# A change to a kernel

A Trainium2 kernel in raw Bass. Each change is traced through the code before it is run; then its result is given, and at the end why.

## The inputs

From the reference program:

~~~python
kernel_name = 'mk_vit_tower_cls_d1_tok_img1024_r4_30b0de'
~~~

The reference program's inputs, by name, type and shape:

~~~text
x: float32 [64, 3, 96, 96]
cls_tok: float32 [1, 1, 256]
L0_tok_W_lin: float32 [256, 768]
L0_tok_b_lin: float32 [256]
L0_tok_class_token: float32 [1, 1, 256]
L0_tok_position_embeddings: float32 [1, 37, 256]
L0_attn_W_up: float32 [256, 1024]
L0_attn_conv_w: float32 [4, 512]
L0_attn_conv_b: float32 [512]
L0_attn_Wq: float32 [128, 4, 4]
L0_attn_Wk: float32 [128, 4, 4]
L0_attn_Wv: float32 [128, 4, 4]
L0_attn_W_ig: float32 [1536, 4]
L0_attn_b_ig: float32 [4]
L0_attn_W_fg: float32 [1536, 4]
L0_attn_b_fg: float32 [4]
L0_attn_norm_w: float32 [512]
L0_attn_skip: float32 [512]
L0_attn_W_down: float32 [512, 256]
L0_ffn_gate_w: float32 [256, 32]
L0_ffn_shared_gate_w: float32 [256, 512]
L0_ffn_shared_up_w: float32 [256, 512]
L0_ffn_shared_down_w: float32 [512, 256]
L0_ffn_routed_gate_w: float32 [32, 256, 512]
L0_ffn_routed_up_w: float32 [32, 256, 512]
L0_ffn_routed_down_w: float32 [32, 512, 256]
~~~

## The kernel

This version passes the check below. Parts that the changes do not touch are left out, as marked.

~~~python
from contextlib import ExitStack
from collections import namedtuple
import numpy as np
import concourse.bass as bass
from concourse import mybir
B, C, HW, P = 64, 3, 96, 16
HP = HW // P
N = HP * HP
S = N + 2
F = C * P * P
D = 256
INNER, NH, PH, PD = 512, 4, 128, 4
TAPS = 4
I = 512
E = 32
T = B * S
GS = 8
G = B // GS
GT = GS * S
TS = 3
R = TS * S
NT = -(-GS // TS)
TILES = G * NT
SHORT = GT - (NT - 1) * R
KF, KD, KI = F // 128, D // 128, INNER // 128
SLOT = 128
EXTRA = (T - 1) // (SLOT + 1)
DW = D + 4
WCOLS = 2 * KD * I + KI * D
# ... lines 30 to 36 left out
def height(j):
    return SHORT if j == NT - 1 else R
def columns(j):
    return slice(j * R, j * R + height(j))
PAIRS = [(slice(0, 2), R), (slice(2, NT), SHORT)]
def groups_phase(nc, block, patches, w_lin, pos, cols, w_up, conv, chan, wq, wk, wv, wvt, w_gates, b_gates,
# ... lines 43 to 45 left out
    fb, ab, mb = banks[0:2], banks[2:6], banks[6:8]
    with ExitStack() as ctx:
        def sb(name, shape, dt=f32):
            return ctx.enter_context(nc.sbuf_tensor(name, shape, dt))
        def sem(name):
            return ctx.enter_context(nc.semaphore(name))
# ... lines 52 to 58 left out
        xn = sb("xn", [R, NT, D])
        xn_hi = sb("xn_hi", [128, KD, GT], f32r)
        xn_lo = sb("xn_lo", [128, KD, GT], f32r)
# ... lines 62 to 64 left out
        h_rows = sb("h_rows", [R, 2, NT, D])
# ... lines 66 to 76 left out
        sd_w = sb("sd_w", [128, KI, D])
# ... lines 78 to 98 left out
        g_mix = sb("g_mix", [R, NT, 2 * NH])
        gl = sb("gl", [R, NT, 2 * NH])
        fabs = sb("fabs", [R, NT, NH])
        fexp = sb("fexp", [R, NT, NH])
        fln = sb("fln", [R, NT, NH])
        logf = sb("logf", [R, NT, NH])
        fsum = sb("fsum", [R, NT, NH])
        a_gate = sb("a_gate", [R, AT])
        top_gate = sb("top_gate", [AT, R])
        top_parts = sb("top_parts", [AT, R], f32r)
        cw = sb("cw", [R, NT, NH, R])
        m_d = sb("m_d", [R, NT, NH])
        exp_md = sb("exp_md", [R, NT, NH])
        norm = sb("norm", [R, NT, NH])
        norm2 = sb("norm2", [R, NT, NH])
        o = sb("o", [R, NT, NH, 128])
        stats_h = sb("stats_h", [R, NT, NH, 6])
        mv_h = sb("mv_h", [R, NT, NH, 2])
        var_h = sb("var_h", [R, NT, NH])
        rstd_h = sb("rstd_h", [R, NT, NH])
        square_h = sb("square_h", [R, NT, NH])
        hst = sb("hst", [128, KI, GT])
        att_t = sb("att_t", [128, KD, GT])
        h2 = sb("h2", [R, 2, NT, D])
        stats2 = sb("stats2", [R, NT, 6])
        mv2 = sb("mv2", [R, NT, 2])
        rstd2 = sb("rstd2", [R, NT])
        xn2 = sb("xn2", [R, NT, D])
        xn2_hi = sb("xn2_hi", [128, KD, GT], f32r)
        xn2_lo = sb("xn2_lo", [128, KD, GT], f32r)
        logits = sb("logits", [R, NT, E])
        top = sb("top", [R, NT, 8])
        top_i = sb("top_i", [R, NT, 8], u32)
        top_f = sb("top_f", [R, NT])
        tanh_s = sb("tanh_s", [R, NT])
        score = sb("score", [R, NT])
# ... lines 135 to 141 stand in the diff
        late = sb("late", [R, NT])
        spot_f = sb("spot_f", [R, NT])
        chosen = sb("chosen", [R, E])
        blank = act_t[:, 0, 0:DW]
        unlisted = act_t[:, 1, 0:EXTRA].bitcast(mybir.dt.int32)
        def within(buffer, pattern, at, shape):
            flat = buffer[:].rearrange(pattern)
            names = "abc"[:len(shape)]
            sizes = {c: n for c, n in zip(names[:-1], shape[:-1])}
            size = int(np.prod(shape))
            return flat[:, at:at + size].rearrange(f"p ({' '.join(names)}) -> p {' '.join(names)}", **sizes)
        up_raw = within(xm, "p a k s t -> p (a k s t)", 0, [KD, 2 * INNER])
        route_raw = within(silu_g, "p k n -> p (k n)", 0, [KD, E])
        q_raw = within(q_t, "p h j t -> p (h j t)", 0, [KI, 128])
        k_raw = within(q_t, "p h j t -> p (h j t)", KI * 128, [KI, 128])
        v_raw = within(att_t, "p k n -> p (k n)", 0, [KI, 128])
        g_raw = within(att_t, "p k n -> p (k n)", KI * 128, [3, KI, 2 * NH])
        up_t = x_act[:, 1].rearrange("p k n -> p (k n)")[:, 0:KI * D].rearrange("p (k d) -> p k d", k=KI)
        pick_raw = o[0:AT].rearrange("p j h d -> p (j h d)")[:, 0:NT * NH * R].rearrange("p (g t) -> p g t", t=R)
        s_w_emb = sem("s_w_emb")
        s_w_front = sem("s_w_front")
        s_w_att = sem("s_w_att")
        s_w_ffn = sem("s_w_ffn")
        s_const = sem("s_const")
        s_prep_mm = sem("s_prep_mm")
        s_prep = sem("s_prep")
        s_patch = sem("s_patch")
        s_emb_mm = sem("s_emb_mm")
        s_ht = sem("s_ht")
        s_h_mm = sem("s_h_mm")
        s_hrows = sem("s_hrows")
        s_st1 = sem("s_st1")
        s_mv1 = sem("s_mv1")
        s_ve1 = sem("s_ve1")
        s_rstd1 = sem("s_rstd1")
        s_xn = sem("s_xn")
# ... lines 178 to 220 left out
        s_sq = sem("s_sq")
        s_last = sem("s_last")
        s_hn = sem("s_hn")
        s_hn_act = sem("s_hn_act")
        s_skip = sem("s_skip")
        s_hnt_mm = sem("s_hnt_mm")
        s_hmix = sem("s_hmix")
        s_hst = sem("s_hst")
        s_wd_mm = sem("s_wd_mm")
        s_att = sem("s_att")
        s_at_mm = sem("s_at_mm")
        s_h2 = sem("s_h2")
        s_st2 = sem("s_st2")
        s_mv2 = sem("s_mv2")
        s_ve2 = sem("s_ve2")
        s_rstd2 = sem("s_rstd2")
        s_xn2 = sem("s_xn2")
        s_xn2t_mm = sem("s_xn2t_mm")
        s_xn2t = sem("s_xn2t")
        s_xn2l = sem("s_xn2l")
        s_rt_mm = sem("s_rt_mm")
        s_lgt = sem("s_lgt")
        s_top = sem("s_top")
        s_topi = sem("s_topi")
        s_hot = sem("s_hot")
        s_ts = sem("s_ts")
        s_score = sem("s_score")
        s_xs = sem("s_xs")
        s_xs_out = sort.s_xs_out
        s_rank_mm = sem("s_rank_mm")
        s_own = sem("s_own")
        s_spot = sem("s_spot")
        s_past = sem("s_past")
        s_id = sort.s_id
        s_blank = sem("s_blank")
        s_zone = sem("s_zone")
# ... lines 257 to 264 stand in the diff
        sort.borrow(cw, o)
        CONV = KI * (TAPS - 1)
        CONSTS = 12 + 2 * TS
        def wait(eng, semaphore, value):
            if value > 0:
                eng.wait_ge(semaphore, value)
        def pipeline(eng, step):
            def group(g):
                return Group(g, g % 2) if 0 <= g < G else None
            for n in range(G):
                step(group(n), group(n - 1), group(n - 2), group(n - 3))
        near, next_last, last = (Group(n, n % 2) for n in range(G - 3, G))
        def rank_bank(m):
            return {G - 2: fb[0], G - 1: ab[0]}.get(m.n, mb[1])
        def xn2_banks(m):
            return fb if m.n >= G - 2 else mb
        def by_act(n):
            return (NT - 1) * NH * n
        def by_dve(n):
            return n
        @block.sync
        def _(sp):
            sp.dma_start(lin_w[:], w_lin).then_inc(s_w_emb, 16)
            def load_patches(f):
                wait(sp, s_emb_mm, KD * f.n)
                src = patches[f.n:f.n + 1].rearrange("g p (k n) -> p (g k) n", k=KF)
                sp.dma_start(patch[:], src).then_inc(s_patch, 16)
            load_patches(Group(0, 0))
            for dst, src in [(pos_t, pos), (col_t, cols)]:
                sp.dma_start(dst[:], src).then_inc(s_w_emb, 16)
            for dst, src in [(up_raw, w_up), (conv_t[:], conv), (chan_t[:], chan)]:
                sp.dma_start(dst, src).then_inc(s_w_front, 16)
            def clear_zones():
                sp.wait_ge(s_blank, 4)
                for zone, row in [(dram.x_zone, D), (dram.b_zone, DW)]:
                    sp.dma_start(zone.rearrange("(e p) d -> p e d", p=SLOT),
                                 blank[:, 0:row].unsqueeze(1).broadcast_to([SLOT, E, row])).then_inc(s_zone, 16)
                sp.dma_start(dram.listed.rearrange("(p k) o -> p (k o)", p=SLOT), unlisted).then_inc(s_zone, 16)
            def xs_out(m):
                sp.wait_ge(s_xs, NT * m.n + NT)
                for b, (tiles, rows) in enumerate(PAIRS):
                    at = m.n * GT + 2 * b * R
                    dst = dram.xs[at:at + rows * (tiles.stop - tiles.start), :]
                    sp.dma_start(dst.rearrange("(j p) d -> p j d", p=rows), xs_rows[0:rows, tiles, :]).then_inc(s_xs_out, 16)
            def base_out(m):
                sp.wait_ge(s_base, 2 * m.n + 2)
                for b, (tiles, rows) in enumerate(PAIRS):
                    at = m.n * GT + 2 * b * R
                    dst = dram.base[at:at + rows * (tiles.stop - tiles.start), :]
                    sp.dma_start(dst.rearrange("(j p) d -> p j d", p=rows), base_rows[0:rows, tiles, 0:D]).then_inc(s_base_out, 16)
# ... lines 315 to 323 left out
            xs_out(near)
            base_out(near)
# ... lines 326 to 337 left out
        def _(pool):
# ... lines 339 to 372 left out
            pool.memset(base_rows[:, :, D:], 0.0).then_inc(s_blank, 1)
            pool.wait_ge(s_blank, 3)
            pool.memset(blank[:, D:D + 1].bitcast(mybir.dt.int32), NOWHERE).then_inc(s_blank, 1)
# ... lines 376 to 386 left out
            def rstd_h_of(a, j):
                pool.wait_ge(s_varh, NT * a.n + j + 1)
                n = height(j)
# ... lines 390 to 398 left out
            def number(m):
                wait(pool, s_base_out, 32 * m.n)
                wait(pool, sort.s_b_put, 16 * NT * m.n)
                pool.tensor_copy(base_rows[:, :, D:D + 1].bitcast(mybir.dt.int32),
# ... lines 403 to 415 left out
            step(None, last, next_last, near)
# ... lines 417 to 422 left out
        def _(act):
# ... lines 424 to 428 left out
            for dst, src in [(down_w[:], w_down), (route_raw, w_route), (sgu_raw[:, 0], w_sgu[:, 0]), (sgu_raw[:, 1], w_sgu[:, 1]),
                             (sd_w[:], w_sd)]:
                act.dma_start(dst, src).then_inc(s_w_ffn, 16)
            def copy(dst, src):
                return act.activation(dst, src, ACT.Copy)
            def split_up():
                act.wait_ge(s_w_front, 3 * 16)
                for z in range(2):
                    half = slice(z * INNER, (z + 1) * INNER)
                    copy(up_hi[:, :, half], up_raw[:, :, half]).then_inc(s_split, 1)
            def split_shared():
                act.wait_ge(s_w_ffn, 5 * 16)
                for c in range(KD):
                    copy(sgu_hi[:, c, :], sgu_raw[:, c]).then_inc(s_split, 1)
                copy(route_w[:, :, 0:E], route_raw).then_inc(s_split, 1)
            def h_rows_of(f):
                for b, (tiles, rows) in enumerate(PAIRS):
                    act.wait_ge(s_h_mm, 2 * f.n + b + 1)
                    dst = h_rows[0:rows, f.p, tiles, :].rearrange("p j d -> p (j d)")
                    copy(dst, fb[b][0:rows, 0:dst.shape[-1]]).then_inc(s_hrows, 1)
            def xn_t_of(f):
                for c in range(KD):
                    act.wait_ge(s_xnt_mm, KD * f.n + c + 1)
                    copy(xn_hi[:, c, :], fb[c][:, 0:GT]).then_inc(s_xnt, 1)
            def xm_of(f, k):
# ... lines 454 to 456 left out
                act.activation(y[:, k].rearrange("p s t -> p (s t)"), fb[k % 2][:, 0:GT], ACT.Identity,
                               bias=conv_t[:, k, TAPS:TAPS + 1], scale=conv_t[:, k, TAPS - 1:TAPS])
                copy(xm[:, f.p, k].rearrange("p s t -> p (s t)"), fb[k % 2][:, 0:GT]).then_inc(s_xm, 1)
            def silu_z_of(f, k):
# ... lines 461 to 464 left out
                act.activation(silu_z[:, f.p, k, :], fb[k % 2][:, 0:GT], ACT.Silu).then_inc(s_sz, 1)
            def mixed_gates(f, bank):
# ... lines 467 to 469 left out
                copy(g_parts[:, 0:short], bank[0:R, GT:GT + short])
                copy(g_parts[0:SHORT, short:], bank[0:SHORT, GT + short:GT + 4 * NH * NT]).then_inc(s_gp, 1)
# ... lines 472 to 477 left out
            def q_of(a):
                for h in range(NH):
# ... lines 480 to 483 left out
                    act.activation(q_t[:, h, NT - 1, 2 * NH:2 * NH + SHORT], ab[h][:, full:GT], ACT.Copy,
                                   scale=float(INNER // NH) ** -0.5).then_inc(s_q, 1)
            def c_t_of(a, j):
                act.wait_ge(s_c_mm, NT * a.n + j + 1)
                n, w = height(j), height(j) + 2 * NH
                copy(c_t[0:n, j, :, 0:w],
# ... lines 490 to 498 left out
            def v_of(a, j):
                act.wait_ge(s_v_mm, NT * a.n + j + 1)
                n = height(j)
                copy(v[0:n, j, :].rearrange("p (h d) -> p h d", h=NH)[:, :, 0:LAST],
# ... lines 503 to 509 left out
            def decay(a, j):
                n = height(j)
                act.wait_ge(s_b_mm, NT * a.n + j + 1)
                for h in range(NH):
                    g = NH * j + h
                    act.activation(cw[0:n, j, h, 0:n], ab[j][0:n, h * n:(h + 1) * n], ACT.Exp,
                                   bias=a_gate[0:n, g:g + 1]).then_inc(s_dmat, 1)
            def exp_m_d(a):
                act.wait_ge(s_md, a.n + 1)
                act.activation(exp_md[:], m_d[:], ACT.Exp).then_inc(s_expmd, 1)
            def head_norm(a, j):
                n = height(j)
                act.wait_ge(s_rstdh, NT * a.n + j + 1)
                for h in range(NH):
                    act.activation(o[0:n, j, h, 0:LAST], ab[j][0:n, h * 128:h * 128 + LAST], ACT.Copy,
                                   scale=rstd_h[0:n, j, h:h + 1]).then_inc(s_hn_act, 1)
            def att_t_of(a, halves=range(KD)):
                for c in halves:
                    act.wait_ge(s_wd_mm, KD * a.n + c + 1)
                    copy(att_t[:, c, :], ab[c][:, 0:GT]).then_inc(s_att, 1)
            def xn2_t_of(m):
                for c in range(KD):
                    act.wait_ge(s_xn2t_mm, KD * m.n + c + 1)
                    copy(xn2_hi[:, c, :], xn2_banks(m)[c][:, 0:GT]).then_inc(s_xn2t, 1)
            def tanh_score(m):
                act.wait_ge(s_top, NT * m.n + NT)
                act.activation(tanh_s[:], top[:, :, 0], ACT.Tanh, scale=0.5).then_inc(s_ts, 1)
            def score_rows(m):
                act.wait_ge(s_score, m.n + 1)
                wait(act, s_xs_out, 32 * m.n)
                wait(act, sort.s_x_put, 16 * NT * m.n)
                for j in range(NT):
                    n = height(j)
                    act.activation(xs_rows[0:n, j, :], xn2[0:n, j, :], ACT.Copy,
                                   scale=score[0:n, j:j + 1]).then_inc(s_xs, 1)
            def silu_g_of(m, k):
# ... lines 546 to 555 stand in the diff
                if f: h_rows_of(f)
                if a:
                    c_t_of(a, 0)
                    c_t_of(a, 1)
                    c_t_of(a, 2)
                    if a.n == 0: mixed_gates(a, mb[0])
                    v_of(a, 0)
                    exp_f(a)
                if f: xn_t_of(f)
                if a:
                    log_f(a)
                    v_of(a, 1)
                    v_of(a, 2)
                if m: xn2_t_of(m)
                if f:
                    xm_of(f, 0)
                    xm_of(f, 1)
                    xm_of(f, 2)
                if a and a.n > 0: skip_of(a)
                if f: xm_of(f, 3)
                if a:
                    decay(a, 0)
                    decay(a, 1)
                    decay(a, 2)
                    exp_m_d(a)
                    if a.n == 0: skip_of(a)
                if m:
                    tanh_score(m)
                    silu_g_of(m, 0)
                    silu_g_of(m, 1)
                if f: silu_z_of(f, 0)
                if f and f.n != 1: x_act_of(f, 0)
                if m: silu_g_of(m, 2)
                if f: silu_z_of(f, 1)
                if m: silu_g_of(m, 3)
                if f and f.n != 1: x_act_of(f, 1)
                if m: score_rows(m)
                if a: head_norm(a, 0)
                if f: silu_z_of(f, 2)
                if a: head_norm(a, 1)
                if f: silu_z_of(f, 3)
# ... lines 597 to 603 stand in the diff
            f, a, m = last, next_last, near
            q_of(a)
            h_rows_of(f)
            c_t_of(a, 0)
            c_t_of(a, 1)
            c_t_of(a, 2)
            v_of(a, 0)
            exp_f(a)
            log_f(a)
            v_of(a, 1)
            xn_t_of(f)
            v_of(a, 2)
            xn2_t_of(m)
            decay(a, 0)
            decay(a, 1)
            xm_of(f, 0)
            decay(a, 2)
            xm_of(f, 1)
            exp_m_d(a)
            tanh_score(m)
            silu_g_of(m, 0)
            skip_of(a)
            xm_of(f, 2)
            head_norm(a, 0)
            xm_of(f, 3)
            silu_g_of(m, 1)
            head_norm(a, 1)
            silu_z_of(f, 0)
            silu_z_of(f, 1)
            silu_z_of(f, 2)
            silu_z_of(f, 3)
            silu_g_of(m, 2)
            score_rows(m)
            att_t_of(a)
# ... lines 638 to 644 stand in the diff
            c_t_of(a, 1)
            c_t_of(a, 2)
            v_of(a, 0)
            exp_f(a)
            log_f(a)
# ... lines 650 to 656 stand in the diff
            exp_m_d(a)
            tanh_score(m)
            skip_of(a)
            silu_g_of(m, 0)
            head_norm(a, 0)
            silu_g_of(m, 1)
            head_norm(a, 1)
# ... lines 664 to 672 stand in the diff
                split(0, 0)
                tanh_score(m)
                silu_g_of(m, 0)
                score_rows(m)
                silu_g_of(m, 1)
                split(0, 1)
                silu_g_of(m, 2)
# ... lines 680 to 686 stand in the diff
            dve.wait_ge(s_w_emb, 3 * 16)
            for c in range(KD):
                dve.tensor_scalar(posb[:, c, :], pos_t[:, c, 1:], col_t[:, c, 0:1], None,
                                  ALU.add).then_inc(s_prep, 1)
                dve.tensor_copy(h_t[:, c, :, 0], col_t[:, c, 2:3].broadcast_to([128, GS])).then_inc(s_prep, 1)
                dve.tensor_scalar(h_t[:, c, :, 1], pos_t[:, c, 0:1].broadcast_to([128, GS]),
                                  col_t[:, c, 1:2], None, ALU.add).then_inc(s_prep, 1)
            dve.wait_ge(s_prep, 6)
            def split_up(z):
                half = slice(z * INNER, (z + 1) * INNER)
                dve.wait_ge(s_split, z + 1)
                dve.tensor_tensor(up_lo[:, :, half], up_raw[:, :, half], up_hi[:, :, half].bitcast(f32),
                                  ALU.subtract).then_inc(s_prep, 1)
            def split_shared():
                for c in range(KD):
                    dve.wait_ge(s_split, 2 + c + 1)
                    dve.tensor_tensor(sgu_lo[:, c, :], sgu_raw[:, c], sgu_hi[:, c, :].bitcast(f32),
                                      ALU.subtract).then_inc(s_prep, 1)
                dve.wait_ge(s_split, 5)
                dve.tensor_tensor(route_w[:, :, E:], route_raw, route_w[:, :, 0:E].bitcast(f32),
                                  ALU.subtract).then_inc(s_prep, 1)
            def merge_weights():
                dve.wait_ge(s_prep_mm, 1)
                dve.tensor_copy(score_w[:].rearrange("p h d -> p (h d)"), ab[0][:, :]).then_inc(s_prep, 1)
                dve.wait_ge(s_prep_mm, 2)
                dve.tensor_copy(gx_w[:].rearrange("p h g -> p (h g)"), ab[1][:, 0:32]).then_inc(s_prep, 1)
                dve.tensor_copy(gm_w[:].rearrange("p h g -> p (h g)"), ab[1][:, 32:64]).then_inc(s_prep, 1)
                dve.wait_ge(s_prep, 11)
                dve.tensor_copy(q_t[:, :, :, 0:2 * NH], gx_w[:].unsqueeze(2).broadcast_to([128, NH, NT, 2 * NH])
                                ).then_inc(s_prep, 1)
                dve.tensor_copy(ident_r[:], ident[:]).then_inc(s_prep, 1)
            def turn_up():
                for b in range(2):
                    dve.wait_ge(s_prep_mm, 3 + b)
                    dve.tensor_copy(up_t[:, 2 * b:2 * b + 2, :].rearrange("p k d -> p (k d)"),
                                    mb[b][:, :]).then_inc(s_prep, 1)
            def mixed_gate_weights():
                dve.wait_ge(s_prep_mm, 5)
                made = mb[1][:, 0:KD * 2 * NH].rearrange("p (c g) -> p c g", c=KD)
# ... lines 726 to 748 left out
            def ln1_stats(f):
                for j in range(NT):
                    if j % 2 == 0:
                        dve.wait_ge(s_hrows, 2 * f.n + j // 2 + 1)
                    n = height(j)
                    dve.bn_stats(stats1[0:n, j, :], h_rows[0:n, f.p, j, :]).then_inc(s_st1, 1)
                for j in range(NT):
                    dve.wait_ge(s_st1, NT * f.n + j + 1)
                    n = height(j)
                    dve.bn_aggr(mv1[0:n, j, :], stats1[0:n, j, :]).then_inc(s_mv1, 1)
            def xn_of(f):
                dve.wait_ge(s_rstd1, f.n + 1)
                for j in range(NT):
                    n = height(j)
                    dve.tensor_scalar(xn[0:n, j, :], h_rows[0:n, f.p, j, :], mv1[0:n, j, 0:1], rstd1[0:n, j:j + 1],
                                      ALU.subtract, ALU.mult).then_inc(s_xn, 1)
            def xn_lo_of(f):
                for c in range(KD):
                    dve.wait_ge(s_xnt, KD * f.n + c + 1)
                    dve.tensor_tensor(xn_lo[:, c, :], fb[c][:, 0:GT], xn_hi[:, c, :].bitcast(f32),
# ... lines 769 to 818 left out
            def weigh(a, j):
                dve.wait_ge(s_dmat, NH * (NT * a.n + j + 1))
                n = height(j)
# ... lines 822 to 829 left out
            def norm_2(a, b):
                tiles, rows = PAIRS[b]
# ... lines 832 to 834 left out
                for j in range(NT)[tiles]:
                    dve.wait_ge(s_pv_mm, NT * a.n + j + 1)
                    dve.tensor_copy(norm[0:rows, j, :], ab[j][0:rows, LAST:512:128]).then_inc(s_nc, 1)
                dve.wait_ge(s_nc, NT * a.n + tiles.stop)
                these, squared = norm[0:rows, tiles], norm2[0:rows, tiles]
                dve.scalar_tensor_tensor(these, these, -1.0, these, ALU.mult, ALU.max).then_inc(s_norm, 1)
                dve.wait_ge(s_norm, done + 1)
                dve.tensor_tensor(these, these, exp_md[0:rows, tiles], ALU.max).then_inc(s_norm, 1)
# ... lines 843 to 847 left out
            def head_stats(a, j):
                n = height(j)
# ... lines 850 to 855 left out
            def head_var(a, j):
                n = height(j)
# ... lines 858 to 865 left out
            def last_channel(a, j):
                n = height(j)
# ... lines 868 to 870 left out
            def head_norm(a, j):
                n = height(j)
# ... lines 873 to 877 left out
            def state(a):
                dve.wait_ge(s_skip, NH * a.n + NH)
                for h in range(NH):
                    if h == 0:
                        dve.wait_ge(s_hnt_mm, a.n + 1)
                    dve.scalar_tensor_tensor(hst[:, h, :], ab[h][:, 0:GT], chan_t[:, h, 0:1], hst[:, h, :],
# ... lines 884 to 887 left out
            def att_t_of(a, c):
                dve.wait_ge(s_wd_mm, KD * a.n + c + 1)
                dve.tensor_copy(att_t[:, c, :], ab[c][:, 0:GT]).then_inc(s_att, 1)
            def h2_of(a):
                for b, (tiles, rows) in enumerate(PAIRS):
                    dve.wait_ge(s_at_mm, 2 * a.n + b + 1)
                    made = ab[2 + b][0:rows, 0:(tiles.stop - tiles.start) * D].rearrange("p (j d) -> p j d", d=D)
                    dve.tensor_tensor(h2[0:rows, a.p, tiles, :], made, h_rows[0:rows, a.p, tiles, :],
                                      ALU.add).then_inc(s_h2, 1)
            def ln2_stats(m):
                for j in range(NT):
                    if j % 2 == 0:
                        dve.wait_ge(s_h2, 2 * m.n + j // 2 + 1)
                    n = height(j)
                    dve.bn_stats(stats2[0:n, j, :], h2[0:n, m.p, j, :]).then_inc(s_st2, 1)
                for j in range(NT):
                    dve.wait_ge(s_st2, NT * m.n + j + 1)
                    n = height(j)
                    dve.bn_aggr(mv2[0:n, j, :], stats2[0:n, j, :]).then_inc(s_mv2, 1)
            def xn2_of(m):
                dve.wait_ge(s_rstd2, m.n + 1)
                for j in range(NT):
                    n = height(j)
                    dve.tensor_scalar(xn2[0:n, j, :], h2[0:n, m.p, j, :], mv2[0:n, j, 0:1], rstd2[0:n, j:j + 1],
                                      ALU.subtract, ALU.mult).then_inc(s_xn2, 1)
            def xn2_lo_of(m):
                for c in range(KD):
                    dve.wait_ge(s_xn2t, KD * m.n + c + 1)
                    dve.tensor_tensor(xn2_lo[:, c, :], xn2_banks(m)[c][:, 0:GT], xn2_hi[:, c, :].bitcast(f32),
                                      ALU.subtract).then_inc(s_xn2l, 1)
            def route(m):
                dve.wait_ge(s_rt_mm, m.n + 1)
                for tiles, rows in PAIRS:
                    made = xn2_banks(m)[0][0:rows, 2 * E * tiles.start:2 * E * tiles.stop]
                    dve.tensor_reduce(logits[0:rows, tiles], made.rearrange("p (j u e) -> p j e u", u=2, e=E), AX.X,
                                      ALU.add).then_inc(s_lgt, 1)
            def choose(m):
                dve.wait_ge(s_lgt, 2 * m.n + 2)
                for j in range(NT):
                    n = height(j)
                    dve.max(top[0:n, j, :], logits[0:n, j, :]).then_inc(s_top, 1)
                for j in range(NT):
                    dve.wait_ge(s_top, NT * m.n + j + 1)
                    n = height(j)
# ... lines 932 to 935 left out
                for j in range(NT):
                    n = height(j)
# ... lines 938 to 942 left out
            def rank_of(m):
                seq = sort.in_order(dve)
                tiles = slice(NT * m.n, NT * m.n + NT)
                dve.wait_ge(s_rank_mm, m.n + 1)
                dve.tensor_tensor(own[:], rank_bank(m)[0:R, 0:NT * E].rearrange("p (j e) -> p j e", e=E),
                                  hot[:, tiles, :], ALU.mult).then_inc(s_own, 1)
                dve.wait_ge(s_own, m.n + 1)
                seq(dve.tensor_reduce(rank[:, tiles], own[:], AX.X, ALU.add))
                seq(dve.tensor_scalar(late[:], rank[:, tiles], SLOT - 0.5, float(NOWHERE), ALU.is_gt, ALU.mult))
                seq(dve.scalar_tensor_tensor(spot_f[:], top_f[:], float(SLOT), rank[:, tiles], ALU.mult, ALU.add))
                dve.tensor_tensor(sort.spot[:, tiles], spot_f[:], late[:], ALU.add).then_inc(s_spot, 1)
            def past_of(m):
                seq = sort.in_order(dve)
                tiles = slice(NT * m.n, NT * m.n + NT)
                seq(dve.tensor_reduce(chosen[:], hot[:, tiles, :].rearrange("p j e -> p e j"), AX.X, ALU.add))
                dve.tensor_tensor(sort.past[:], sort.past[:], chosen[:], ALU.add).then_inc(s_past, 1)
            def expert_act(m, k):
                if m.n == 0 and k == 0:
                    dve.wait_ge(s_zone, 3 * 16)
                dve.wait_ge(s_sg, KI * m.n + k + 1)
                dve.wait_ge(s_gu_mm, 2 * KI * m.n + 2 * k + 2)
                dve.tensor_tensor(act_t[:, k, :], silu_g[:, k % 2, :], mb[1][:, 0:GT], ALU.mult).then_inc(s_act, 1)
            def base_of(m):
                wait(dve, s_base_out, 32 * m.n)
                wait(dve, sort.s_b_put, 16 * NT * m.n)
                for b, (tiles, rows) in enumerate(PAIRS):
                    dve.wait_ge(s_ft_mm, 2 * m.n + b + 1)
                    made = mb[b][0:rows, 0:(tiles.stop - tiles.start) * D].rearrange("p (j d) -> p j d", d=D)
                    dve.tensor_tensor(base_rows[0:rows, tiles, 0:D], made, h2[0:rows, m.p, tiles, :],
# ... lines 972 to 1040 left out
            f, a, m = last, next_last, near
# ... lines 1042 to 1092 left out
            base_of(near)
# ... lines 1094 to 1145 left out
        def _(pe):
# ... lines 1147 to 1160 left out
            def turn_up():
                pe.wait_ge(s_prep, 13)
                for k in range(KI):
                    for c in range(KD):
                        at = (k % 2) * D + c * 128
                        for up_w in (up_hi, up_lo):
                            last = pe.matmul(mb[k // 2][:, at:at + 128], up_w[:, c, k * 128:(k + 1) * 128],
# ... lines 1168 to 1170 left out
            def mixed_gate_weights():
                pe.wait_ge(s_prep, 20)
                for c in range(KD):
                    for k in range(KI):
                        last = pe.matmul(mb[1][:, 8 * c:8 * c + 8], up_t[:, k, c * 128:(c + 1) * 128], gm_w[:, k],
# ... lines 1176 to 1189 left out
            def to_rows(dst, src, done):
                for b, (tiles, rows) in enumerate(PAIRS):
                    for j in range(NT)[tiles]:
                        for c in range(KD):
                            last = pe.transpose(dst[b][0:rows, (j % 2) * D + c * 128:(j % 2) * D + (c + 1) * 128],
                                                src[:, c, columns(j)], ident[:])
                    last.then_inc(done, 1)
            def h_rows_of(f):
# ... lines 1198 to 1200 left out
                to_rows(fb, h_t[:].rearrange("p c s t -> p c (s t)"), s_h_mm)
            def to_columns(dst, src, ready, n, done):
                for c in range(KD):
                    for j in range(NT):
                        if c == 0:
                            pe.wait_ge(ready, NT * n + j + 1)
                        rows = height(j)
                        last = pe.transpose(dst[c][:, columns(j)], src[0:rows, j, c * 128:(c + 1) * 128],
# ... lines 1209 to 1218 left out
            def up(f, k):
# ... lines 1220 to 1227 left out
                split_product(fb[k % 2][:, 0:GT], (up_hi, up_lo), (xn_hi, xn_lo), k * 128).then_inc(s_up_mm, 1)
            def q_of(a, heads_at):
# ... lines 1230 to 1232 left out
                for h in heads_at:
# ... lines 1234 to 1237 left out
                    pe.matmul(ab[h][:, 0:GT], score_w[:, h], x_act[:, a.p, h, :],
                              start=True, stop=True).then_inc(s_q_mm, 1)
            def xm_tile(a, h, j):
                return xm[:, a.p, h, TS * j:TS * j + height(j) // S, :].rearrange("p s t -> p (s t)")
            def v_of(a, j):
# ... lines 1243 to 1245 left out
                for h in range(NH):
                    last = pe.matmul(ab[j][0:height(j), h * 128:(h + 1) * 128], xm_tile(a, h, j), v_w[:, h],
                                     start=True, stop=True)
                last.then_inc(s_v_mm, 1)
            def mixed_gates(f):
                if f.n == 0:
                    bank = mb[0]
# ... lines 1253 to 1256 left out
                for j in range(NT):
                    tile = columns(j)
                    dst = bank[0:height(j), GT + 16 * j:GT + 16 * (j + 1)]
# ... lines 1260 to 1265 left out
            def scores(a, j):
                n, w = height(j), height(j) + 2 * NH
                if j == 0:
                    pe.wait_ge(s_q, NH * a.n + NH)
                for h in range(NH):
                    last = pe.matmul(ab[j][0:n, h * w:(h + 1) * w], x_act[:, a.p, h, columns(j)],
# ... lines 1272 to 1284 left out
            def decay(a, j):
                if j == 0:
                    pe.wait_ge(s_parts, 2 * a.n + 2)
                n = height(j)
# ... lines 1289 to 1295 left out
            def heads(a, j):
                n = height(j)
# ... lines 1298 to 1302 left out
            def heads_t(a):
# ... lines 1304 to 1306 left out
                for j in range(NT):
                    for h in range(NH):
                        n = height(j)
                        last = pe.transpose(ab[h][:, columns(j)], o[0:n, j, h, :], ident[0:n, 0:n])
                last.then_inc(s_hnt_mm, 1)
            def down(a):
                if a.n == 0:
                    pe.wait_ge(s_w_ffn, 5 * 16)
                for k in range(KI):
# ... lines 1316 to 1318 left out
                    for c in range(KD):
                        last = pe.matmul(ab[c][:, 0:GT], down_w[:, k, c * 128:(c + 1) * 128], hst[:, k, :],
# ... lines 1321 to 1323 left out
            def att_rows(a):
                pe.wait_ge(s_att, KD * a.n + KD)
                to_rows(ab[2:4], att_t, s_at_mm)
            def route(m):
                pe.wait_ge(s_xn2l, KD * m.n + KD)
                if m.n == 0:
                    pe.wait_ge(s_prep, 25)
                for j in range(NT):
                    tile, n = columns(j), height(j)
                    for c in range(KD):
                        pe.matmul(xn2_banks(m)[0][0:n, 2 * j * E:2 * (j + 1) * E], xn2_hi[:, c, tile], route_w[:, c],
                                  start=(c == 0), stop=False)
                    for c in range(KD):
                        last = pe.matmul(xn2_banks(m)[0][0:n, 2 * j * E:(2 * j + 1) * E], xn2_lo[:, c, tile],
                                         route_w[:, c, 0:E], start=False, stop=(c == KD - 1))
                last.then_inc(s_rt_mm, 1)
            def ranks(m):
                pe.wait_ge(s_hot, NT * m.n + NT)
                pe.wait_ge(sort.s_const2, 7)
                wait(pe, s_past, m.n)
                if m.n < G - 2:
                    pe.wait_ge(s_act, KI * m.n + 2)
                dst = rank_bank(m)[0:R, 0:NT * E]
                tile0 = NT * m.n
                pe.matmul(dst, sort.before[:], hot[:, tile0:tile0 + NT, :], start=True, stop=False)
                pe.matmul(dst, sort.ones_bf[:], sort.past[:].unsqueeze(1).broadcast_to([R, NT, E]),
                          start=False, stop=False)
                for d in range(1, NT):
                    last = pe.matmul(dst[:, d * E:], sort.ones_bf[:], hot[:, tile0:tile0 + NT - d, :],
                                     start=False, stop=(d == NT - 1))
                last.then_inc(s_rank_mm, 1)
            def gate_up(m, k):
                if k == 0:
                    pe.wait_ge(s_lgt, 2 * m.n + 2)
                    if m.n == 0:
                        pe.wait_ge(s_prep, 24)
                else:
                    pe.wait_ge(s_sg, KI * m.n + k)
                for u in range(2):
                    if u and k:
                        pe.wait_ge(s_act, KI * m.n + k)
                    if u and k == 2 and m.n < G - 2:
# ... lines 1366 to 1381 stand in the diff
                if a:
                    scores(a, 0)
                    scores(a, 1)
                    scores(a, 2)
                    if a.n == 0: mixed_gates(a)
                    v_of(a, 0)
                    v_of(a, 1)
                if f and f.n == 0: stream(ab[3], lin_w, 4)
                if f: to_columns(fb, xn, s_xn, f.n, s_xnt_mm)
                if f and f.n == 0: stream(ab[3], lin_w, 1)
                if a: v_of(a, 2)
                if m: to_columns(mb, xn2, s_xn2, m.n, s_xn2t_mm)
                if f: up(f, 0)
                if a: f_sums(a)
                if f:
                    up(f, 1)
                    up(f, 2)
                if a: gates_t(a)
                if f: up(f, 3)
                if f and f.n == 0: merge_weights()
                if m: route(m)
                if a:
                    tops_t(a)
                    decay(a, 0)
                    decay(a, 1)
                    decay(a, 2)
                if f: up(f, 4)
                if m: gate_up(m, 0)
                if a:
                    heads(a, 0)
                    heads(a, 1)
                if a and a.n == 0:
                    heads(a, 2)
                if f: up(f, 5)
                if a and a.n > 0:
                    heads(a, 2)
                if m: gate_up(m, 1)
                if f:
                    if f.n > 0: mixed_gates(f)
                    up(f, 6)
                if m:
                    ranks(m)
# ... lines 1424 to 1432 stand in the diff
                    turn_up()
                    stream(ab[3], lin_w, 1)
                    mixed_gate_weights()
                if a: down(a)
                if f: q_of(f, range(0, 1))
                if a: att_rows(a)
            pipeline(pe, step)
            f, a, m = last, next_last, near
            q_of(a, range(1, NH))
            h_rows_of(f)
            scores(a, 0)
            scores(a, 1)
            scores(a, 2)
            v_of(a, 0)
            v_of(a, 1)
            to_columns(fb, xn, s_xn, f.n, s_xnt_mm)
            v_of(a, 2)
            to_columns(mb, xn2, s_xn2, m.n, s_xn2t_mm)
            f_sums(a)
            gates_t(a)
            up(f, 0)
            tops_t(a)
            decay(a, 0)
            decay(a, 1)
            decay(a, 2)
            route(m)
            up(f, 1)
            heads(a, 0)
            heads(a, 1)
            gate_up(m, 0)
            heads(a, 2)
            up(f, 2)
            up(f, 3)
            gate_up(m, 1)
            up(f, 4)
            up(f, 5)
            mixed_gates(f)
            up(f, 6)
            ranks(m)
            heads_t(a)
            up(f, 7)
            gate_up(m, 2)
# ... lines 1475 to 1494 stand in the diff
            route(m)
            decay(a, 2)
            stream(fb[1], sd_w, 1)
            heads(a, 0)
            heads(a, 1)
            gate_up(m, 0)
            heads(a, 2)
            gate_up(m, 1)
            ranks(m)
# ... lines 1504 to 1514 stand in the diff
            stream(ab[1], sd_w, 1)
            route(m)
            gate_up(m, 0)
            ranks(m)
            gate_up(m, 1)
            pe.wait_ge(s_past, G)
# ... lines 1521 to 1529 stand in the diff
        self.dram, self.banks = dram, banks
        self.steps = 0
        def sb(name, shape, dt=f32):
            return ctx.enter_context(nc.sbuf_tensor(name, shape, dt))
        def sem(name):
            return ctx.enter_context(nc.semaphore(name))
        self.ident = sb("ident", [128, 128])
        self.x_act = sb("x_act", [128, 2, KI, GT])
        self.silu_z = sb("silu_z", [128, 2, KI, GT])
        self.down_w = sb("down_w", [128, KI, D])
        self.lin_w = sb("lin_w", [128, KF, D])
        assert KD * I <= KI * GT and KF >= KI
        self.wts = [b[:].rearrange("p a k t -> p (a k t)")[:, 0:2 * KD * I] for b in (self.x_act, self.silu_z)]
        self.wts_down = [w[:, 0:KI, :].rearrange("p k d -> p (k d)") for w in (self.down_w, self.lin_w)]
        self.s_wts = [sem(f"s_wts{i}") for i in range(4)]
        self.s_wts_down = [sem(f"s_wts_down{i}") for i in range(4)]
        self.hot = sb("hot", [R, TILES, E], bf16)
        self.base_rows = sb("base_rows", [R, NT, DW])
        self.rank = sb("rank", [R, TILES])
        self.spot = sb("spot", [R, TILES], u32)
        self.past = sb("past", [R, E], bf16)
        self.token = sb("token", [R, TILES], i32)
        self.before = sb("before", [R, R], bf16)
        self.ones_bf = sb("ones_bf", [R, R], bf16)
        self.ones_e = sb("ones_e", [R, E])
        self.levels = sb("levels", [R, EXTRA])
        self.iota_p = sb("iota_p", [R, 1])
        self.n_slots = sb("n_slots", [R, E])
        self.end_slot = sb("end_slot", [R, E])
        self.start_row = sb("start_row", [R, E])
        self.ended = sb("ended", [R, E])
        self.slot_e = sb("slot_e", [R, 1])
        self.table = sb("table", [1, EXTRA + 1], i32)
        self.late_f = sb("late_f", [R, TILES])
        self.early = sb("early", [R, TILES])
        self.late_spot = sb("late_spot", [R, TILES], u32)
# ... lines 1566 to 1605 left out
    def scatter(self, pool, zone, rows, j, t, done):
        n = height(j)
# ... lines 1608 to 1614 left out
    def constants(self, pool):
# ... lines 1616 to 1623 left out
        for dst, pattern, base, cm in [(self.levels, [[SLOT, EXTRA]], SLOT, 0), (self.iota_p, [[1, 1]], 0, 1),
                                       (self.token, [[GT, G], [R, NT]], 0, 1)]:
# ... lines 1626 to 1662 left out
def experts_phase(nc, block, w_exp, out, dram, sort, banks):
# ... lines 1664 to 1667 left out
    with ExitStack() as ctx:
        def sb(name, shape, dt=f32):
            return ctx.enter_context(nc.sbuf_tensor(name, shape, dt))
        def sem(name):
            return ctx.enter_context(nc.semaphore(name))
        wts23 = sb("wts23", [128, 2, 2 * KD * I])
        wts_down23 = sb("wts_down23", [128, 2, KI * D])
        wts = sort.wts + [wts23[:, i, :] for i in range(2)]
        wts_down = sort.wts_down + [wts_down23[:, i, :] for i in range(2)]
        xg = sb("xg", [128, 4, D])
# ... lines 1678 to 1685 left out
        rows = sb("rows", [128, 4, D])
# ... lines 1687 to 1793 left out
        def _(pool):
            def list_late(t):
                n = height(t % NT)
# ... lines 1797 to 1812 left out
            def gather_late_base(k):
# ... lines 1814 to 1817 left out
                gather(dram.base, bg[:, k % 4, 0:D], k - E, s_base_late[k % 4])
# ... lines 1819 to 1829 left out
            for k in range(E):
# ... lines 1831 to 1849 left out
                scatter(k, bg[:, k % 4, D:D + 1].bitcast(u32))
# ... lines 1851 to 1856 left out
        def _(dve):
            def rows_of(k):
# ... lines 1859 to 1861 left out
                dve.scalar_tensor_tensor(rows[:, k % 4, :], banks[6 + k % 2][:, 0:D], 1.0, bg[:, k % 4, 0:D],
# ... lines 1863 to 1867 left out
            def x_lo_of(k):
                e = k % 2
                dve.wait_ge(s_xgt, k + 1)
                dve.tensor_tensor(x_lo[:, e, :], banks[0][:, e * D:(e + 1) * D], x_hi[:, e, :].bitcast(f32),
# ... lines 1872 to 1902 left out
        def _(act):
            def x_of(k):
                e = k % 2
                act.wait_ge(s_xgt_mm, k + 1)
                act.activation(x_hi[:, e, :], banks[0][:, e * D:(e + 1) * D], ACT.Copy).then_inc(s_xgt, 1)
# ... lines 1908 to 1940 left out
        def _(pe):
            def x_of(k):
                fetched(pe, k, s_x_in, s_x_late)
                wait(pe, s_x_lo, k - 1)
                for c in range(KD):
                    last = pe.transpose(banks[0][:, (k % 2) * D + c * 128:(k % 2) * D + (c + 1) * 128],
# ... lines 1947 to 1964 left out
            def down(k):
# ... lines 1966 to 1970 left out
                for c in range(KI):
                    last = pe.matmul(banks[6 + k % 2][:, 0:D], act_et[:, k % 2, c, :],
                                     wts_down[k % 4][:, c * D:(c + 1) * D], start=(c == 0), stop=(c == KI - 1))
# ... lines 1974 to 1993 left out
def vit_tower(nc, patches, w_lin, pos, cols, w_up, conv, chan, wq, wk, wv, wvt, w_gates, b_gates,
              w_down, w_route, w_sgu, w_sd, w_exp, out):
    f32, i32 = mybir.dt.float32, mybir.dt.int32
    dram = Dram(nc.dram_tensor("xs_rows_dram", (T, D), f32).ap(),
                nc.dram_tensor("base_rows_dram", (T, D), f32).ap(),
                nc.dram_tensor("x_zone_dram", (E * SLOT, D), f32).ap(),
                nc.dram_tensor("b_zone_dram", (E * SLOT, DW), f32).ap(),
                nc.dram_tensor("listed_dram", (EXTRA * SLOT, 1), i32).ap())
    with ExitStack() as ctx:
        banks = [ctx.enter_context(nc.psum_tensor(f"bank{i}", [128, 512], f32)) for i in range(8)]
# ... lines 2004 to 2016 left out
def kernel(**inputs):
# ... lines 2018 to 2024 left out
    laid = {
# ... lines 2026 to 2042 left out
        "w_exp": np.concatenate(
            [a[L + "ffn_routed_gate_w"].reshape(E, KD, 128, I).transpose(0, 2, 1, 3).reshape(E, 128, KD * I),
             a[L + "ffn_routed_up_w"].reshape(E, KD, 128, I).transpose(0, 2, 1, 3).reshape(E, 128, KD * I),
             a[L + "ffn_routed_down_w"].reshape(E, KI, 128, D).transpose(0, 2, 1, 3).reshape(E, 128, KI * D)], 2),
# ... lines 2047 to 2051 left out
    out = nc.dram_tensor("out", (T, D), mybir.dt.float32, kind="ExternalOutput").ap()
    vit_tower(nc, *args, out)
    r = run_bass_kernel_spmd(nc, [laid], core_ids=[0])
    return r.results[0]["out"].reshape(B, S, D)
~~~

## The check

Each version is built for the chip and then run in the instruction-level simulator with its race detector on. The run must end, and the outputs must be finite and agree with the reference within bounds. A version can fail by a data race, a semaphore race, a deadlock, NaN or inf, wrong values, a read of memory that it has not written, or a refusal by the build. The simulator fills memory that was never written with NaN and refuses most reads of bytes that still belong to an earlier tile.

## Change 1, to the kernel above

~~~diff
--- before.py
+++ after.py
@@ -135,7 +135,6 @@
         xs_rows = sb("xs_rows", [R, NT, D])
         silu_g = sb("silu_g", [128, 2, GT])
         act_t = sb("act_t", [128, KI, GT])
-        ffn_t = sb("ffn_t", [128, KD, GT])
         base_rows = sort.base_rows
         hot, rank = sort.hot, sort.rank
         own = logits
@@ -257,8 +256,6 @@
         s_gu_mm = sem("s_gu_mm")
         s_sg = sem("s_sg")
         s_act = sem("s_act")
-        s_sd_mm = sem("s_sd_mm")
-        s_ffn = sem("s_ffn")
         s_ft_mm = sem("s_ft_mm")
         s_base = sort.s_base
         s_base_out = sort.s_base_out
@@ -546,10 +543,6 @@
                 act.wait_ge(s_gu_mm, 2 * KI * m.n + 2 * k + 1)
                 wait(act, s_act, KI * m.n + k - 1)
                 act.activation(silu_g[:, k % 2, :], mb[0][:, 0:GT], ACT.Silu).then_inc(s_sg, 1)
-            def ffn_t_of(m, halves=range(KD)):
-                for c in halves:
-                    act.wait_ge(s_sd_mm, KD * m.n + c + 1)
-                    copy(ffn_t[:, c, :], mb[c][:, 0:GT]).then_inc(s_ffn, 1)
             def step(e, f, a, m):
                 if a: q_of(a)
                 if f and f.n == 0: split_up()
@@ -597,7 +590,6 @@
                 if f and f.n == 1:
                     x_act_of(f, 0)
                     x_act_of(f, 1)
-                if m: ffn_t_of(m)
                 if a: att_t_of(a)
                 if f and f.n == 1: split_shared()
             pipeline(act, step)
@@ -638,7 +630,6 @@
             silu_g_of(m, 3)
             x_act_of(f, 0)
             x_act_of(f, 1)
-            ffn_t_of(m, (0,))
             a, m = last, next_last
             q_of(a)
             c_t_of(a, 0)
@@ -650,7 +641,6 @@
             v_of(a, 1)
             xn2_t_of(m)
             v_of(a, 2)
-            ffn_t_of(near, (1,))
             decay(a, 0)
             decay(a, 1)
             decay(a, 2)
@@ -664,9 +654,7 @@
             silu_g_of(m, 2)
             silu_g_of(m, 3)
             score_rows(m)
-            ffn_t_of(m, (0,))
             att_t_of(a, (0,))
-            ffn_t_of(m, (1,))
             def last_group(split):
                 m = last
                 xn2_t_of(m)
@@ -680,7 +668,6 @@
                 split(1, 0)
                 silu_g_of(m, 3)
                 split(1, 1)
-                ffn_t_of(m)
             sort.last_act = last_group
         @block.vector
         def _(dve):
@@ -1366,16 +1353,14 @@
                         pe.wait_ge(s_own, m.n + 1)
                     at = u * I + k * 128
                     split_product(mb[u][:, 0:GT], (sgu_hi, sgu_lo), (xn2_hi, xn2_lo), at).then_inc(s_gu_mm, 1)
-            def shared_down(m, halves=range(KD)):
-                pe.wait_ge(s_act, KI * m.n + KI)
-                for c in halves:
+            def ffn_rows(m, tiles=range(NT)):
+                for j in tiles:
                     for k in range(KI):
-                        last = pe.matmul(mb[c][:, 0:GT], sd_w[:, k, c * 128:(c + 1) * 128], act_t[:, k, :],
-                                         start=(k == 0), stop=(k == KI - 1))
-                    last.then_inc(s_sd_mm, 1)
-            def ffn_rows(m):
-                pe.wait_ge(s_ffn, KD * m.n + KD)
-                to_rows(mb, ffn_t, s_ft_mm)
+                        pe.wait_ge(s_act, KI * m.n + (k + 1 if j == 0 and k < KI - 1 else KI))
+                        last = pe.matmul(mb[j // 2][0:height(j), (j % 2) * D:(j % 2 + 1) * D], act_t[:, k, columns(j)],
+                                         sd_w[:, k, :], start=(k == 0), stop=(k == KI - 1))
+                    if j > 0:
+                        last.then_inc(s_ft_mm, 1)
             def step(e, f, a, m):
                 if a: q_of(a, range(1, NH))
                 if f: h_rows_of(f)
@@ -1424,9 +1409,8 @@
                     gate_up(m, 2)
                 if m: gate_up(m, 3)
                 if f: up(f, 7)
-                if m: shared_down(m)
+                if m: ffn_rows(m)
                 if e: embed(e, 0)
-                if m: ffn_rows(m)
                 if a: heads_t(a)
                 if e: embed(e, 1)
                 if f and f.n == 0:
@@ -1475,20 +1459,19 @@
             down(a)
             gate_up(m, 3)
             att_rows(a)
-            shared_down(m, (0,))
+            ffn_rows(m, (0, 1))
             a, m = last, next_last
             q_of(a, range(NH))
             scores(a, 0)
             scores(a, 1)
             scores(a, 2)
             v_of(a, 0)
-            shared_down(near, (1,))
+            ffn_rows(near, (2,))
             v_of(a, 1)
             to_columns(fb, xn2, s_xn2, m.n, s_xn2t_mm)
             v_of(a, 2)
             f_sums(a)
             gates_t(a)
-            ffn_rows(near)
             tops_t(a)
             decay(a, 0)
             decay(a, 1)
@@ -1504,11 +1487,10 @@
             gate_up(m, 2)
             gate_up(m, 3)
             heads_t(a)
-            shared_down(m, (0,))
+            ffn_rows(m, (0, 1))
             down(a)
             att_rows(a)
-            shared_down(m, (1,))
-            ffn_rows(m)
+            ffn_rows(m, (2,))
             m = last
             stream(ab[1], sd_w, 1)
             to_columns(fb, xn2, s_xn2, m.n, s_xn2t_mm)
@@ -1521,9 +1503,8 @@
             sort.count(pe)
             gate_up(m, 2)
             gate_up(m, 3)
-            shared_down(m)
+            ffn_rows(m)
             sort.slot_table(pe)
-            ffn_rows(m)
 class Sort:
     def __init__(self, ctx, nc, dram, banks):
         f32, i32, u32, bf16 = (mybir.dt.float32, mybir.dt.int32, mybir.dt.uint32, mybir.dt.bfloat16)
~~~

### Trace

1. The hunks in order.
   - Buffer `ffn_t` and semaphores `s_sd_mm`, `s_ffn` are dropped.
   - ACT loses `ffn_t_of`, its only printed user of those names, and every call to it: in `step`, in the `near` and `next_last` tails, and in `last_group`.
   - PE loses `shared_down`. `ffn_rows(m, tiles)` now multiplies `act_t[:, k, columns(j)]` (stationary) by `sd_w[:, k, :]` (moving) into `mb[j // 2]`, columns `(j % 2) * D` onward, with a per-k wait on `s_act` and an increment of `s_ft_mm` when `j > 0`.
   - In the pipeline step, `ffn_rows(m)` takes the place of `shared_down(m)`, ahead of `embed(e, 0)`.
   - In the tails, `ffn_rows` is split into tiles (0, 1) and (2,) for `near` and `next_last`, and is whole for `last`.

2. Shapes. GT = 8*38 = 304, R = 114, NT = 3, SHORT = 76, KI = 4, D = 256.
   - For j = 0 the stationary operand is [128, 114], the moving one [128, 256], and the output `mb[0][0:114, 0:256]`.
   - j = 1 goes to `mb[0][0:114, 256:512]`, and j = 2 to `mb[1][0:76, 0:256]`.
   - Each output stays inside one 2 KiB bank, and `sd_w` and `act_t` are both fp32 SBUF tensors that the old `shared_down` already multiplied, with roles exchanged. The sum over k of act_t.T @ sd_w gives token rows, which is what the old product followed by a transpose gave. The algebra holds.

3. Do two groups in `mb[0]` disturb each other? The j = 0 group ends with `stop=(k == KI - 1)` before j = 1 starts at disjoint columns. The `start=True` of j = 1 clears has_written bits but not data, as the Trainium skill states in its PSUM page, and j = 0 receives no more adds. This closes.

4. Does the consumer's count agree? `base_of` waits for `s_ft_mm` at `2 * m.n + b + 1`. Increments come after j = 1 and after j = 2, two per group. b = 0 covers tiles 0 and 1, and b = 1 covers tile 2. For m.n = 0 the values are 1 and 2; for m.n = 7 they are 15 and 16. The counts agree, split calls included.

5. `act_t` reuse: could DVE overwrite `act_t[:, 0]` for the next group while `ffn_rows` still reads it? `expert_act(m+1, 0)` waits for `s_gu_mm` at `2*KI*(m.n+1) + 2`, which PE posts after the previous group's `ffn_rows` in program order. In the tails, `ffn_rows(near, (2,))` and `ffn_rows(m, (2,))` also stand before the next group's `gate_up(m, 0)`. MATMULs complete in program order, so the read is done first.

6. Waits removed with `shared_down`: it opened with `pe.wait_ge(s_act, KI * m.n + KI)` before any write to `mb`. The new waits at j = 0 are `KI*m.n + 1`, `+2`, `+3`, `+4` for k = 0..3, and `+4` throughout for j = 1 and 2. The operand side is right: `act_t[:, k, :]` is written by the (k+1)-th `s_act` increment of the group. What of the output bank?

7. Who last used `mb[0]`? `gate_up(m, 3)` with u = 0 writes `mb[0][:, 0:GT]`. ACT then reads it in `act.activation(silu_g[:, k % 2, :], mb[0][:, 0:GT], ACT.Silu).then_inc(s_sg, 1)` for k = 3, after `s_gu_mm >= 8*m.n + 7`. That read posts `s_sg = 4*m.n + 4`, and DVE's `expert_act(m, 3)` waits for it before posting `s_act = 4*m.n + 4`. So the old wait covered the read.

8. PE's trip for the last group, m.n = 7.
   - `gate_up(m, 3)` waits for `s_sg >= 31`, writes `mb[0]`, and posts `s_gu_mm = 63`.
   - u = 1 waits for `s_act >= 31`, writes `mb[1]`, and posts 64.
   - `ffn_rows(m)` is the next printed call. j = 0, k = 0 waits for `s_act >= 29`, already met, and issues a `start=True` matmul into `mb[0][0:114, 0:256]`. k = 1 and k = 2 need 30 and 31, also met. Only k = 3 waits for 32.
   - ACT's Silu for k = 3 posts `s_sg = 32`, and PE has waited for nothing above 31 there. The write and the read are unordered. In `last_group` a `split(1, 0)` even precedes `silu_g_of(m, 3)` on ACT, so the read may come late.

9. Could the u = 1 wait order it indirectly? `s_act >= 4*m.n + 3` comes from `expert_act(m, 2)`, which needs `s_sg` at +3 and `s_gu_mm` at +6. Neither follows the k = 3 Silu. It does not.

10. Could intervening PE calls order it in the other places?
    - For `near`, `att_rows(a)` stands between, and its only wait is `s_att`. ACT's printed `att_t_of(a)` is issued before `silu_g_of(m, 3)`, so it proves nothing about that read.
    - In the pipeline step `up(f, 7)` stands between. Its waits are left out; ACT's `silu_z_of(f, 1)`, the last printed reader of `fb[1]` before it, comes before `silu_g_of(m, 3)`.
    - For `next_last`, `heads_t(a)` has left-out waits.
    - The `last` and `near` cases stand without those lines.

11. Overlap: partitions 0–113, columns 0–255 of `mb[0]` are written by PE while ACT may read partitions 0–127, columns 0–303. These are the same bytes, and the Trainium skill also gives simultaneous TensorE write and ScalarE read of one bank and quadrant as a PSUM collision.

12. What about `mb[1]`? j = 2 issues only after `s_act >= 4*m.n + 4`, posted by the DVE op that reads `mb[1]` for k = 3. That bank is safe.

13. Deadlock: the k = 3 wait needs `expert_act(m, 3)`, which needs only `gate_up(m, 3)`, issued earlier on PE. No cycle appears. `sd_w` is covered by `pe.wait_ge(s_w_ffn, 5 * 16)` in `down(0)`.

14. Weighing: product, layout and counts hold. The early waits for j = 0 protect the `act_t` slices but not `mb[0]`, still owed to the k = 3 Silu. That missing order exists on every schedule, while wrong values would depend on timing. The forecast is a data race between PE's write and ACT's read of `mb[0]`.

Verdict before the run: it fails with a data race (chance of passing: 5 in 100).

### Result

The version failed with a data race.

~~~text
PsumBankConflict: PSUM bank conflict (core 0): Activation READ(bank6) and the earlier PE WRITE(bank6) both use PSUM bank 6, partitions 0-31, and nothing orders them: the earlier instruction is PE instruction #513 and engine Activation is only synchronized with PE instructions through #498.
Prior Instruction I-4128 :  PE Matmult wait:S[s_act]>=3 out=[dt.float32@bank6_set:[[512, 114], [1, 256]]] in=[dt.float32@sd_w_set+512:[[1024, 128], [1, 256]], dt.float32@act_t_set+608:[[1216, 128], [1, 114]]] start_tensor_calc=False stop_tensor_calc=False tile_size=(128, 128) tile_position=(0, 0) 
Current Instruction I-755 : ACT Activation wait:S[s_act]>=2 out=[dt.float32@silu_g_set+304:[[608, 128], [1, 304]]] in=[dt.float32@bank6_set:[[512, 128], [1, 304]], 0, 1, 0] func=ActivationFunctionType.Silu  update:S[s_sg]++1
~~~

## Trying a fix

Steps 7 and 8 found this fault; the message shows it at m.n = 0. `bank6` is `mb[0]`. `act_t_set+608` with `s_act>=3` is PE's j = 0, k = 2 matmul; `silu_g_set+304` with `s_act>=2` is ACT's k = 3 Silu. PE needs `s_sg >= KI * m.n + KI` first.

~~~diff
--- before.py
+++ after.py
@@ -1355,4 +1355,5 @@
                     split_product(mb[u][:, 0:GT], (sgu_hi, sgu_lo), (xn2_hi, xn2_lo), at).then_inc(s_gu_mm, 1)
             def ffn_rows(m, tiles=range(NT)):
+                pe.wait_ge(s_sg, KI * m.n + KI)
                 for j in tiles:
                     for k in range(KI):
~~~

The k = 3 Silu posts the fourth `s_sg` of its group, so every call of `ffn_rows` now writes `mb[0]` after that read, while the per-k `s_act` waits stay. The Silu needs only `s_gu_mm` and `s_act` counts already on their way, so no cycle appears. The remaining risk is order that the dropped `s_ffn` wait lent to later PE writes, such as `embed(e, 1)` or `decay`, whose own waits are left out. Chance of passing: 82 in 100.

The patched version passed the check.

The pass confirms that waiting for the last Silu removes the fault; the version was not run on a chip. The patch cures it, giving up only the overlap of the early matmuls with that Silu. "every call of `ffn_rows` now writes `mb[0]`" is false: a `(2,)` call writes `mb[1]`, where the wait is redundant. "`decay`, whose own waits are left out" is true at most in part: `pe.wait_ge(s_parts, 2 * a.n + 2)` is printed, and only the end of `decay` is left out.

## Why change 1 failed

Two engines that use one PSUM bank and quadrant need an order between them: this rests on the check and on the PSUM page of the Trainium skill. Before the change, the full `s_act` wait at the head of `shared_down` supplied it through `expert_act(m, 3)`.

A chip is exposed too (not run): if the Silu is late, PE overwrites the gate product before it is read, or overlaps the read, a `PSUM_COLLISION` with wrong data.

The trace in hindsight. Steps 6 to 8 decided it and hold: they set operand readiness apart from the output bank. One clause of step 13 is false: `expert_act(m, 3)` does not need only `gate_up(m, 3)`, since it also waits for `s_sg` from the k = 3 Silu, as step 7 says. The forecast does not rest on it.

The trace worked the last group, while the message names m.n = 0 in the pipeline step. Step 10 left that place open because the waits of `up(f, 7)` are left out; the message settles that they give no order there. The `next_last` case behind `heads_t(a)` was not settled by the failing run, and the wait in the patched version covers it as well. No second fault showed.

To carry over. When one wait is split into earlier per-slice waits, check what else the old wait covered: besides the operand slices, the last use by another engine of the PSUM bank and quadrants that the first early matmul writes.
